# A change to a kernel

A Trainium2 kernel in raw Bass. Each change is traced through the code before it is run; then its result is given, and at the end why.

## The inputs

From the reference program:

~~~python
kernel_name = 'mk_gnn_ffn_d1_gnn_r8_6b59af'
~~~

The reference program's inputs, by name, type and shape:

~~~text
x: float32 [1250, 512]
src: int32 [20000]
dst: int32 [20000]
L0_gnn_Wq: float32 [512, 2048]
L0_gnn_bq: float32 [2048]
L0_gnn_Wk: float32 [512, 2048]
L0_gnn_bk: float32 [2048]
L0_gnn_Wv: float32 [512, 2048]
L0_gnn_bv: float32 [2048]
L0_gnn_Wskip: float32 [512, 2048]
L0_gnn_bskip: float32 [2048]
L0_gnn_Wlin: float32 [2048, 512]
L0_gnn_blin: float32 [512]
L0_gnn_gamma: float32 [512]
L0_gnn_beta: float32 [512]
L0_ffn_and_w1: float32 [160, 160]
L0_ffn_and_b1: float32 [160]
L0_ffn_and_w2: float32 [160, 160]
L0_ffn_and_b2: float32 [160]
L0_ffn_or_w1: float32 [160, 160]
L0_ffn_or_b1: float32 [160]
L0_ffn_or_w2: float32 [160, 160]
L0_ffn_or_b2: float32 [160]
L0_ffn_xor_w1: float32 [160, 160]
L0_ffn_xor_b1: float32 [160]
L0_ffn_xor_w2: float32 [160, 160]
L0_ffn_xor_b2: float32 [160]
~~~

## The kernel

This version passes the check below. Parts that the changes do not touch are left out, as marked.

~~~python
from contextlib import ExitStack
import numpy as np
import concourse.bass as bass
from concourse import mybir
F32 = mybir.dt.float32
F32R = mybir.dt.float32r
BF16 = mybir.dt.bfloat16
F16 = mybir.dt.float16
I32 = mybir.dt.int32
U16 = mybir.dt.uint16
U8 = mybir.dt.uint8
ALU = mybir.AluOpType
ACT = mybir.ActivationFunctionType
AX_X = mybir.AxisListType.X
N = 1250
E = 20000
D = 512
H = 4
P = 128
R = 128
NT = -(-N // R)
# ... lines 22 to 28 left out
NS = -(-N // P)
XW = NS * P
LAST_ROWS = N - (NS - 1) * P
SPARE = 2 * ER
RESULTS = 3
RING = 13
MARGIN = 2
SCALE = 1.0 / float(np.sqrt(D))
MASKED = 1.0e30
EPS = 1e-5
# ... lines 39 to 44 stand in the diff
LAST_G = 3 * (H - 1)
COLS = [(0, 512), (512, 512), (1024, N - 1024)]
PLANES = 6
NP = -(-N // PLANES)
# ... lines 49 to 83 left out
def graph_layer(nc, x, src, dst, weights, bias_cols, blin, gamma, beta, mlp_w1, mlp_w2, mlp_b2, out):
    mats = nc.dram_tensor("products", [2 * H, P, 2, KC, D], F32).ap()
    with ExitStack() as ctx:
        at = [(nc.sbuf_base + 511) // 512 * 512]
        sizes = {F32: 4, F32R: 4, I32: 4, BF16: 2, F16: 2, U16: 2}
        def put(name, shape, dt):
            t = nc.alloc_sbuf_tensor_at(name, shape, dt, offset=at[0])
            at[0] += (int(np.prod(shape[1:])) * sizes[dt] + 31) // 32 * 32
            return t
        def sem(name):
            return ctx.enter_context(nc.semaphore(name))
        xT_at = at[0]
        xT = [put(f"xT_{s}", [P, KC, XW], F32R) for s in ("hi", "lo")]
        first_at = at[0]
# ... lines 98 to 100 left out
        acc = put("acc", [P, NT, D], F32)
        ident = put("ident", [P, P], F32)
# ... lines 103 to 118 left out
        nib_id = put("nib_id", [P, 16], F32)
        eps_pow = put("eps_pow", [P, NT], F32)
        stats = put("stats", [P, NT, 6], F32)
        mv = put("mv", [P, NT, 2], F32)
        veps = put("veps", [P, NT], F32)
# ... lines 124 to 130 stand in the diff
        arena = at[0]
        opnd = [[put(f"opnd{i}_{s}", [P, KC, D], F32R) for s in ("hi", "lo")] for i in range(4)]
        stage = [put(f"stage{i}", [P, KC, D], F32) for i in range(2)]
# ... lines 134 to 159 left out
        rows = stage[0][0:4, 2, :]
        cd_rows = stage[1][0:2 * H].rearrange("p k n -> p (k n)")[:, 0:XW]
        assert at[0] <= nc.sbuf_usable_end, at[0] - nc.sbuf_usable_end
        at[0] = ring_at
        srow_bc = put("srow_bc", [P, D], F32)
        assert at[0] <= ring_at + 2 * RING * NP, at[0] - ring_at
        at[0] = edge_p_at
        vrow_bc = put("vrow_bc", [P, D], F32)
        assert at[0] <= edge_p_at + 2 * 4 * ET + 4 * NP, at[0] - edge_p_at
        at[0] = xT_at
        early = [put(f"early{i}", [P, KC, D], F32) for i in range(2)]
        assert at[0] <= first_at, at[0] - first_at
        at[0] = (aside_at + 31) // 32 * 32
# ... lines 173 to 181 stand in the diff
        gbuf = put("gbuf", [P, 2, KC, D], F32R)
        tT = put("tT", [P, 2, KC, T_SLOTS, P], F32R)
# ... lines 184 to 186 left out
        prob = [put(f"prob{i}", [P, N], F32) for i in range(2)]
        assert at[0] <= nc.sbuf_usable_end, at[0] - nc.sbuf_usable_end
# ... lines 189 to 206 stand in the diff
        ps_bcast = [ps_s[0:R, 2 * BANK:3 * BANK], ps_r[0:R, 1, :]]
# ... lines 208 to 217 stand in the diff
        stage_in = [sem(f"stage_in{i}") for i in range(2)]
        first_in = [[sem(f"first_in{n}_{k}") for k in range(KC)] for n in range(2)]
        first_hi, first_lo, diag_ready = sem("first_hi"), sem("first_lo"), sem("diag_ready")
        early_in = [sem(f"early_in{i}") for i in range(2)]
        prod_out = [sem(f"prod_out{i}") for i in range(KC)]
# ... lines 223 to 244 left out
        rot_done, rot_hi, rot_free = sem("rot_done"), sem("rot_hi"), sem("rot_free")
        scores_done, mask_ready, top_ready = sem("scores_done"), sem("mask_ready"), sem("top_ready")
        shift_ready, nbias_ready, exp_done = sem("shift_ready"), sem("nbias_ready"), sem("exp_done")
# ... lines 248 to 257 stand in the diff
        def raw(n):
            return early[n - 2] if n in (2, 3) else stage[n % 2]
# ... lines 260 to 264 left out
        fill = {}
        highs = {}
        for last in (False, True):
# ... lines 268 to 271 left out
            for k in range(NT + 6):
# ... lines 273 to 280 left out
                if k < 2:
                    fill[last, "y", NT - 2 + k] = c
# ... lines 283 to 291 stand in the diff
            jobs = t_jobs.get(k, []) + ([] if last else next_jobs.get(k, []))
            return [(fill[last, "t", job], *job) for job in jobs]
# ... lines 294 to 307 left out
        def rot(h, local):
            return 4 + 20 * h + local
        @block.sync
        def _(sp):
# ... lines 312 to 333 left out
            sp.dma_start(srow_bc[0:R, :], blin.partition_broadcast(R)).then_inc(blin_in, 16)
            sp.wait_ge(prod_done, 12 * H)
            for i in range(KC):
                sp.wait_ge(prod_out[i], 32 * H)
            sp.dma_start(gbuf[:].bitcast(F32), mats[0]).then_inc(g_in, 16)
            sp.dma_start(mbuf[:].bitcast(F32), mats[1]).then_inc(m_in, 16)
            with sp.Fori(0, H - 1) as h:
                sp.wait_ge(rot_done, rot(h, LAST_Y + 1))
                sp.dma_start(mbuf[:].bitcast(F32), mats[bass.ds(2 * h + 3, 1)][0]).then_inc(m_in, 16)
                sp.wait_ge(rot_done, rot(h, LAST_T + 1))
                sp.dma_start(gbuf[:].bitcast(F32), mats[bass.ds(2 * h + 2, 1)][0]).then_inc(g_in, 16)
            sp.wait_ge(rot_done, rot(H - 1, LAST_Y + 1))
            sp.dma_start(gamma_bc[0:R, :], gamma.partition_broadcast(R)).then_inc(tail_in, 16)
# ... lines 347 to 365 stand in the diff
            nc.gpsimd.iota(node_id[0:ER, :], [[1, XW]], base=0, channel_multiplier=0,
                           allow_small_or_imprecise_dtypes=True).then_inc(ids_ready, 1)
            nc.gpsimd.memset(ones[:], 1.0).then_inc(pool_step, 1)
            nc.gpsimd.memset(ident[:], 0.0).then_inc(pool_step, 1)
            nc.gpsimd.memset(sel[:], 0.0).then_inc(pool_step, 1)
            nc.gpsimd.memset(eps_pow[:], -0.5).then_inc(pool_step, 1)
# ... lines 372 to 380 left out
            nc.gpsimd.affine_select(out=sel[:, 0, :], in_=sel[:, 0, :], compare_op=ALU.is_ge, fill=1.0,
                                    base=-2, pattern=[[0, R]], channel_multiplier=1).then_inc(consts_ready, 1)
            nc.gpsimd.affine_select(out=sel[:, 1, :], in_=sel[:, 1, :], compare_op=ALU.is_ge, fill=1.0,
                                    base=1, pattern=[[0, R]], channel_multiplier=-1).then_inc(consts_ready, 1)
# ... lines 385 to 389 left out
            def link(ins):
                steps[0] += 1
                ins.then_inc(pool_step, 1)
                pool.wait_ge(pool_step, steps[0])
            def factors(t, ready):
                link(nc.gpsimd.tensor_scalar(veps[0:R, t], mv[0:R, t, 1], EPS, None, ALU.add))
                link(nc.gpsimd.tensor_tensor(rstd[0:R, t], veps[0:R, t], eps_pow[0:R, t], ALU.pow))
                link(nc.gpsimd.tensor_tensor(nmr[0:R, t], mv[0:R, t, 0], rstd[0:R, t], ALU.mult))
                nc.gpsimd.tensor_scalar(nmr[0:R, t], nmr[0:R, t], -1.0, None, ALU.mult).then_inc(ready, 1)
            for p in range(3 * H):
                for i in range(KC):
                    if p % 3 != K_PROD:
                        store_product(p, i)
# ... lines 403 to 451 stand in the diff
                for n in operands(p):
                    if n % 2 == odd:
# ... lines 454 to 461 left out
                        nc.scalar.activation(opnd[n % 4][0][:], raw(n)[:], ACT.Copy).then_inc(hi_ready[odd], 1)
# ... lines 463 to 468 left out
            def save_counts(d):
                act.wait_ge(nibbles_ready, d + 1)
                planes = count[0:R, d, :].rearrange("p (b two n) -> p two b n", two=2, n=NP)
                for half in range(2):
                    digits = nibble[half][0:R, :].bitcast(U8).rearrange("p (n b) -> p b n", b=4)
                    nc.scalar.activation(planes[:, half], digits[:, 0:PLANES // 2, :], ACT.Copy,
                                         accum_out=planesum[0:R, d, half:half + 1]).then_inc(count_saved, 1)
# ... lines 476 to 528 left out
            def mask(d):
                nc.scalar.activation(maskb[0:R, :], count[0:R, d, 0:N], ACT.Relu, scale=-MASKED,
                                     bias=big[0:R, 0:1]).then_inc(mask_ready, 1)
            def rotating_hi(h, local, kind, a):
                r = rot(h, local)
                act.wait_ge(rot_done, r + 1)
                if kind == "y":
                    nc.scalar.activation(y[:, 0, a, :], ps_r[:, local % 2, :], ACT.Copy).then_inc(rot_hi, 1)
                    return
                parts, w = t_part(*a)
                for j, c in enumerate(parts):
                    ins = nc.scalar.activation(t_slice(0, c, a[0]), t_bank(local, a[0], j), ACT.Identity,
                                               bias=g0_now[:, c:c + 1])
                ins.then_inc(rot_hi, 1)
            def pt_high(h, d, groups):
                for j in groups:
                    a, w = PT_GROUPS[j]
                    m = 3 * (NT * h + d) + j
                    act.wait_ge(pt_done, m + 1)
# ... lines 548 to 568 stand in the diff
            act.wait_ge(g0_ready, 1)
# ... lines 570 to 573 left out
            mask(0)
            def head(h, last):
                for t in range(NT - 2):
# ... lines 577 to 586 stand in the diff
                                             bias=nbias[0:R, d:d + 1]).then_inc(exp_done, 1)
# ... lines 588 to 592 left out
                    for local, g, half in side_fills(last, d):
# ... lines 594 to 603 stand in the diff
        @block.vector
        def _(dve):
            steps = [0]
            def link(ins):
                steps[0] += 1
                ins.then_inc(dve_step, 1)
                dve.wait_ge(dve_step, steps[0])
            def split_lo(p, odd):
                for n in operands(p):
                    if n % 2 == odd:
                        dve.wait_ge(hi_ready[odd], n // 2)
                        nc.vector.tensor_tensor(opnd[n % 4][1][:], raw(n)[:], opnd[n % 4][0][:].bitcast(F32),
                                                ALU.subtract).then_inc(split_ready[odd], 1)
# ... lines 617 to 640 left out
            def save_product(p, some):
                h, kind = divmod(p, 3)
                for i in some:
# ... lines 644 to 648 left out
                        nc.vector.tensor_tensor(a, wbank[bank_of("P", p, i)], a, ALU.add).then_inc(prod_free, 1)
                        continue
                    dve.wait_ge(prod_hi, 4 * (2 * h + kind) + i + 1)
                    ins = nc.vector.tensor_tensor(prod[1][:, i, :], wbank[bank_of("P", p, i)], prod[0][:, i, :].bitcast(F32),
# ... lines 653 to 714 left out
            for k in range(KC):
                diagonal = early[1][:, k, P * k:P * k + P]
                ins = nc.vector.tensor_tensor(diagonal, diagonal, ident[:], ALU.add)
# ... lines 718 to 812 left out
            def rotating_lo(h, local, kind, a, last=False):
# ... lines 814 to 820 left out
                for j, c in enumerate(parts):
                    ins = nc.vector.scalar_tensor_tensor(
# ... lines 823 to 825 left out
                ins.then_inc(rot_free, 1)
            def pt_low(h, d, groups):
                for j in groups:
# ... lines 829 to 831 left out
                    nc.vector.tensor_tensor(pT[:, 1, a:a + w, 0:R],
# ... lines 833 to 943 stand in the diff
                        dve.wait_ge(scores_done, n + 1)
# ... lines 945 to 950 left out
                        nc.vector.tensor_tensor(shift[0:R, d:d + 1], top[0:R, d:d + 1], cd_col(h, d),
                                                ALU.add).then_inc(shift_ready, 1)
# ... lines 953 to 958 stand in the diff
                        dve.wait_ge(exp_done, n + 1)
# ... lines 960 to 965 left out
                        dve.wait_ge(zcl_ready, n + 1)
# ... lines 967 to 980 stand in the diff
        @block.tensor
        def _(pe):
# ... lines 983 to 1165 left out
            def transposes(h, d, groups):
                n = NT * h + d
                pe.wait_ge(prob_ready, n + 1)
                for j in groups:
                    a, w = PT_GROUPS[j]
                    pe.wait_ge(pt_free, 3 * n + (2 if j == 2 else 1))
                    for k in range(w):
                        rows = P if a + k < NS - 1 else LAST_ROWS
                        ins = nc.tensor.transpose(ps_t[0:rows, (3 * d + j) % 2, R * k:R * k + R],
                                                  prob[d % 2][0:R, P * (a + k):P * (a + k) + rows], ident[0:R, 0:R])
                    ins.then_inc(pt_done, 1)
            def outputs(h, d):
                n = NT * h + d
                pe.wait_ge(pt_free, 3 * n + 3)
                pe.wait_ge(acc_ready, NT + n)
                if d == 0:
                    pe.wait_ge(rot_free, rot(h, LAST_Y + 1))
                for t in range(NS):
                    if t == PT_GROUPS[2][0]:
                        pe.wait_ge(pt_free, 3 * n + 4)
                    ins = mm3(ps_o[:, :], [pT[:, s, t, :] for s in range(2)],
                              [y[:, s, t, :] for s in range(2)], t == 0, t == NS - 1)
                ins.then_inc(out_ps, 1)
            pe.wait_ge(g_in, 16)
            pe.wait_ge(skip_free, NT - 1)
# ... lines 1191 to 1196 left out
            def head(h, last):
# ... lines 1198 to 1204 stand in the diff
                        for local, g, part_ in side_fills(last, d):
                            score_side(h, local, g, part_)
# ... lines 1207 to 1220 stand in the diff
                    if d != NT + 1:
                        for local, g, half in side_fills(last, d):
                            if g == 0:
                                pe.wait_ge(g_in, 16 * (h + 2))
                            score_side(h, local, g, half)
                    if d < 2:
# ... lines 1227 to 1244 stand in the diff
_INS = ["x", "src", "dst", "Wq", "Wk", "Wv", "Wlin", "Wskip", "biases", "blin", "gamma", "beta", "mlp_w1",
        "mlp_w2", "mlp_b2"]
def kernel(**inputs):
    import concourse.bacc as _bacc
    from concourse.bass_utils import run_bass_kernel_spmd as _run
    def g(name):
        return np.ascontiguousarray(inputs[name])
    def rows_first(w):
# ... lines 1253 to 1260 stand in the diff
        "dst": np.ascontiguousarray(g("dst").reshape(ET, ER).T),
# ... lines 1262 to 1266 left out
        "biases": np.ascontiguousarray(np.stack([g(f"L0_gnn_{b}") for b in ("bq", "bk", "bv", "bskip")])
                                       .reshape(4, H * KC, P).transpose(2, 0, 1)),
# ... lines 1269 to 1275 stand in the diff
    nc = _bacc.Bacc("TRN2", target_bir_lowering=False, num_devices=1)
# ... lines 1277 to 1283 left out
~~~

## The check

Each version is built for the chip and then run in the instruction-level simulator with its race detector on. The run must end, and the outputs must be finite and agree with the reference within bounds. A version can fail by a data race, a semaphore race, a deadlock, NaN or inf, wrong values, a read of memory that it has not written, or a refusal by the build. The simulator fills memory that was never written with NaN and refuses most reads of bytes that still belong to an earlier tile. The race detector takes semaphore waits and drains, with what follows from them, as order. Queue order serves between TensorE's matmuls and transposes, except in the row-tile case below; on another engine it does not order a compute instruction's write after an earlier compute instruction's read, whatever the distance. It also counts as data races, when nothing orders them, two engines on one PSUM bank and 32-partition quadrant, reads included; two matmuls from different row tiles of one tiling mode into one bank and quadrant; and two Pool instructions in which different Q7 cores both read or both write the same 16 partitions, the cores being counted from each operand's start partition. A wait on an engine's compute instruction covers its earlier compute instructions. Most reads of SBUF or PSUM bytes last written under another tensor's name are refused, padding included.

## Change 1, to the kernel above

~~~diff
--- before.py
+++ after.py
@@ -39,6 +39,10 @@
 BANK = 512
 HID = 160
 FEAT = 6
+OPS = 3
+ROW_FEAT = 2 * FEAT
+FEAT_ROWS = 3 * OPS * ROW_FEAT
+Z_LOW = 80
 ROUND = 12582912.0
 LO_HI_OUT = 80
 G_PROD, M_PROD, K_PROD = range(3)
@@ -124,7 +128,7 @@
         rstd = put("rstd", [P, NT], F32)
         nmr = put("nmr", [P, NT], F32)
         big = put("big", [P, 1], F32)
-        row_mask = put("row_mask", [3 * FEAT, 2], F32)
+        row_mask = put("row_mask", [FEAT_ROWS, 2], F32)
         g0_now = put("g0_now", [P, KC], F32)
         small = ones
         at[0] = (at[0] + 511) // 512 * 512
@@ -173,9 +177,13 @@
         x_aside = put("x_aside", [P, X_ASIDE, D], F32)
         assert at[0] <= acc_at, at[0] - acc_at
         at[0] = first_at
-        feat3 = put("feat3", [P, 2, 3 * FEAT], F32R)
-        featT = put("featT", [3 * FEAT, 2, R], F32R)
-        assert at[0] <= first_at + 2 * N, at[0] - first_at
+        feat3 = put("feat3", [P, 3, OPS, ROW_FEAT], F32R)
+        featT = put("featT", [FEAT_ROWS, R], F32R)
+        feat_hi = put("feat_hi", [P, 2, FEAT], F32R)
+        feat_lo = put("feat_lo", [P, 2, FEAT], F32R)
+        z_low = [put(f"z_low{i}", [P, Z_LOW], F32) for i in range(2)]
+        junk = put("junk", [P, D], BF16)
+        assert at[0] <= first_at + 2 * 2 * PLANES * NP, at[0] - first_at
         at[0] = arena
         tail_at = at[0]
         mbuf = put("mbuf", [P, 2, KC, D], F32R)
@@ -189,18 +197,24 @@
         at[0] = arena
         gamma_bc = put("gamma_bc", [P, D], F32)
         beta_bc = put("beta_bc", [P, D], F32)
-        w2_bc = put("w2_bc", [P, 3 * HID], F32)
-        w1_parts = put("w1_parts", [3 * FEAT, 3 * HID], F32R)
-        b2_bc = put("b2_bc", [P, 3], F32)
-        xres = put("xres", [P, D], F32)
-        xz = [put(f"xz{i}", [P, D], F32) for i in range(RESULTS)]
-        w1_raw = xz[2][0:3 * FEAT, 0:3 * HID]
+        w2_bc = put("w2_bc", [P, OPS * HID], F32)
+        w1_parts = put("w1_parts", [FEAT_ROWS, 2, OPS * HID], F32R)
+        b2_bc = put("b2_bc", [P, OPS], F32)
+        xres_at = at[0]
+        xres = [put(f"xres{i}", [P, D], F32) for i in range(2)]
+        centred = put("centred", [P, D], F32)
+        tail_end = at[0]
+        at[0] = xres_at
+        w1_raw = put("w1_raw", [FEAT_ROWS, 2, OPS * HID], F32)
+        assert at[0] <= xres_at + 2 * 4 * D
+        at[0] = tail_end
         assert at[0] <= arena + 2 * KC * D * 4, at[0] - arena
         ps_s = ctx.enter_context(nc.psum_tensor("ps_s", [P, 3 * BANK], F32))
         ps_t = ctx.enter_context(nc.psum_tensor("ps_t", [P, 2, BANK], F32))
         ps_o = ctx.enter_context(nc.psum_tensor("ps_o", [P, BANK], F32))
         ps_r = ctx.enter_context(nc.psum_tensor("ps_r", [P, 2, BANK], F32))
         wbank = [ps_t[:, 0, :], ps_t[:, 1, :], ps_o[:, :], ps_r[:, 0, :]]
+        ps_feat = ps_s[0:FEAT_ROWS, 2 * BANK + 256:2 * BANK + 256 + R]
         ps_brow = ps_r[0:4, 1, :]
         ps_uv = ps_s[0:2 * H, BANK:3 * BANK].rearrange("p (a n) -> p a n", a=2)
         ps_uvT = [ps_s[:, BANK * (1 + a):BANK * (1 + a) + KC * 2 * H] for a in range(2)]
@@ -208,10 +222,12 @@
         ps_cd = ps_s[0:R, 0:NT * 2 * H].rearrange("p (t s h) -> p t h s", s=2, h=H)
         ps_cc = ps_s[0:R, NT * 2 * H:NT * 2 * H + H]
         ps_total = ps_s[0:1, BANK:BANK + NT * SUMS]
-        s_flag = small[0:R, 80:83]
-        s_act = small[0:R, 83:84]
-        s_w = [small[0:R, 92 + 3 * i:95 + 3 * i] for i in range(2)]
-        s_gate = [small[0:R, 98 + i:99 + i] for i in range(2)]
+        s_bits, s_top, s_nib = small[0:R, 0:64], small[0:R, 64:68], small[0:R, 68:72]
+        s_w = [small[0:R, 72 + OPS * i:72 + OPS * i + OPS] for i in range(2)]
+        s_gate = [small[0:R, 78 + i:79 + i] for i in range(2)]
+        s_b2 = [small[0:R, 80 + i:81 + i] for i in range(2)]
+        s_act, s_flag, s_part = small[0:R, 82:83], small[0:R, 83:86], small[0:R, 86:89]
+        s_sel, hot = small[0:R, 90:92], small[0:R, 96:128]
         x_in, edges_in, bias_in, tail_in = sem("x_in"), sem("edges_in"), sem("bias_in"), sem("tail_in")
         blin_in = sem("blin_in")
         g_in, m_in, xres_in, out_done = sem("g_in"), sem("m_in"), sem("xres_in"), sem("out_done")
@@ -248,10 +264,13 @@
         prob_ready, zcl_ready, zinv_ready = sem("prob_ready"), sem("zcl_ready"), sem("zinv_ready")
         pt_done, pt_hi, pt_free = sem("pt_done"), sem("pt_hi"), sem("pt_free")
         out_ps, acc_ready = sem("out_ps"), sem("acc_ready")
-        h_var, h_rstd, h_norm, h_res = sem("h_var"), sem("h_rstd"), sem("h_norm"), sem("h_res")
-        z_var, z_rstd, z_norm = sem("z_var"), sem("z_rstd"), sem("z_norm")
-        rows_marked, w1_ready, gate_ready = sem("rows_marked"), sem("w1_ready"), sem("gate_ready")
-        feat_ready, z_final, o_ready = sem("feat_ready"), sem("z_final"), sem("o_ready")
+        h_mean, h_square, h_rstd = sem("h_mean"), sem("h_square"), sem("h_rstd")
+        xb_ready, res_ready = sem("xb_ready"), sem("res_ready")
+        z_mean, z_square, z_rstd, z_scale = sem("z_mean"), sem("z_square"), sem("z_rstd"), sem("z_scale")
+        rows_marked, w1_ready = sem("rows_marked"), sem("w1_ready")
+        z_low_ready, choice_ready, gate_ready = sem("z_low_ready"), sem("choice_ready"), sem("gate_ready")
+        feat_ready, featT_done, featT_ready = sem("feat_ready"), sem("featT_done"), sem("featT_ready")
+        o_scaled, o_ready = sem("o_scaled"), sem("o_ready")
         block = ctx.enter_context(nc.Block())
         def x_tile(t):
             return x_aside[0:R, t, :] if t < X_ASIDE else acc[0:R, t, :]
@@ -283,9 +302,6 @@
                     highs[last, c] = saved
                     c += 1
                     saved += 1
-                if last and 0 <= k - 4 < NT:
-                    fill[last, "feat", k - 4] = c
-                    c += 1
         LAST_Y = fill[False, "y", NT - 1]
         LAST_T = fill[False, "t", t_jobs[7][-1]]
         def side_fills(last, k):
@@ -347,19 +363,23 @@
             sp.dma_start(beta_bc[0:R, :], beta.partition_broadcast(R)).then_inc(tail_in, 16)
             sp.dma_start(w2_bc[0:R, :], mlp_w2.partition_broadcast(R)).then_inc(tail_in, 16)
             sp.dma_start(b2_bc[0:R, :], mlp_b2.partition_broadcast(R)).then_inc(tail_in, 16)
-            for i in range(3):
-                sp.dma_start(w1_raw[FEAT * i:FEAT * i + FEAT, :], mlp_w1).then_inc(tail_in, 16)
-            for t in range(NT + 4):
-                if t < NT:
-                    if t >= 1:
-                        sp.wait_ge(h_res, t)
-                    rows = min(R, N - R * t)
-                    sp.dma_start(xres[0:rows, :], x[R * t:R * t + rows, :]).then_inc(xres_in, 16)
-                if t >= 4:
-                    done = t - 4
-                    sp.wait_ge(o_ready, done + 1)
-                    rows = min(R, N - R * done)
-                    sp.dma_start(out[R * done:R * done + rows, :], acc[0:rows, done, :]).then_inc(out_done, 16)
+            sp.dma_start(w1_raw[:], mlp_w1).then_inc(tail_in, 16)
+            def load_x(t):
+                rows = min(R, N - R * t)
+                sp.dma_start(xres[t % 2][0:rows, :], x[R * t:R * t + rows, :]).then_inc(xres_in, 16)
+            def store(t):
+                rows = min(R, N - R * t)
+                sp.wait_ge(o_ready, t + 1)
+                sp.dma_start(out[R * t:R * t + rows, :], acc[0:rows, t, :]).then_inc(out_done, 16)
+            sp.wait_ge(w1_ready, 1)
+            for t in range(2):
+                load_x(t)
+            for d in range(3, NT + 5):
+                if d - 5 >= 0:
+                    store(d - 5)
+                if d - 1 < NT:
+                    sp.wait_ge(res_ready, d - 2)
+                    load_x(d - 1)
             sp.wait_ge(out_done, 16 * NT)
         @block.gpsimd
         def _(pool):
@@ -403,49 +423,59 @@
                 if p == MEASURED[-1][1][0]:
                     pool.wait_ge(ln_var, 1)
                     factors(slice(0, NT), ln_rstd)
-            pool.wait_ge(tail_in, 7 * 16)
+            pool.wait_ge(tail_in, 5 * 16)
             link(nc.gpsimd.memset(row_mask[:, 0:1], 1.0))
-            for base, way in ((-FEAT, 1), (2 * FEAT - 1, -1)):
+            for base, way in ((-OPS * ROW_FEAT, 1), (2 * OPS * ROW_FEAT - 1, -1)):
                 link(nc.gpsimd.affine_select(out=row_mask[:, 0:1], in_=row_mask[:, 0:1], compare_op=ALU.is_ge,
                                              fill=0.0, base=base, pattern=[[0, 1]], channel_multiplier=way))
             nc.gpsimd.tensor_scalar(row_mask[:, 1:2], row_mask[:, 0:1], -1.0, 1.0, ALU.mult,
                                     ALU.add).then_inc(rows_marked, 1)
+            def inverse_spread(t, square, ready):
+                link(nc.gpsimd.tensor_scalar(veps[0:R, t:t + 1], stats[0:R, t, square:square + 1], 1.0 / D, EPS,
+                                             ALU.mult, ALU.add))
+                nc.gpsimd.tensor_tensor(rstd[0:R, t:t + 1], veps[0:R, t:t + 1], eps_pow[0:R, t:t + 1],
+                                        ALU.pow).then_inc(ready, 1)
+            def h_factor(t):
+                pool.wait_ge(h_square, t + 1)
+                inverse_spread(t, 1, h_rstd)
+            def z_factors(t):
+                pool.wait_ge(z_square, t + 1)
+                inverse_spread(t, 3, z_rstd)
+                pool.wait_ge(z_rstd, t + 1)
+                nc.gpsimd.tensor_scalar(stats[0:R, t, 4:5], rstd[0:R, t:t + 1], 1.0, None, ALU.add)
+                nc.gpsimd.tensor_scalar(nmr[0:R, t:t + 1], mv[0:R, t, 1:2], rstd[0:R, t:t + 1], -1.0,
+                                        ALU.mult, ALU.mult).then_inc(z_scale, 1)
             def choice(t):
-                z, w, gate = xz[t % RESULTS], s_w[t % 2], s_gate[t % 2]
-                pool.wait_ge(z_norm, t + 1)
-                if t >= 2:
-                    pool.wait_ge(z_final, t - 1)
+                z, w = z_low[t % 2], s_w[t % 2]
+                pool.wait_ge(z_low_ready, t + 1)
                 link(nc.gpsimd.tensor_scalar(s_flag, z[0:R, 1:4], 0.5, None, ALU.is_gt))
-                nc.gpsimd.tensor_scalar(gate, z[0:R, 0:1], 0.5, 2.0, ALU.is_ge, ALU.mult)
                 nc.gpsimd.tensor_copy(w[:, 0:1], s_flag[:, 0:1])
                 link(nc.gpsimd.tensor_scalar(s_act, s_flag[:, 0:1], -1.0, 1.0, ALU.mult, ALU.add))
                 link(nc.gpsimd.tensor_tensor(w[:, 1:2], s_act, s_flag[:, 1:2], ALU.mult))
                 link(nc.gpsimd.tensor_tensor(w[:, 2:3], s_act, w[:, 1:2], ALU.subtract))
-                link(nc.gpsimd.tensor_tensor(s_act, w[:, 2:3], s_flag[:, 2:3], ALU.mult))
+                nc.gpsimd.tensor_tensor(s_act, w[:, 2:3], s_flag[:, 2:3], ALU.mult).then_inc(choice_ready, 1)
+            def gates(t):
+                z, w, gate, b2 = z_low[t % 2], s_w[t % 2], s_gate[t % 2], s_b2[t % 2]
+                pool.wait_ge(choice_ready, t + 1)
                 link(nc.gpsimd.tensor_tensor(s_act, s_act, w[:, 2:3], ALU.subtract))
+                nc.gpsimd.tensor_tensor(s_part, w, b2_bc[0:R, :], ALU.mult)
+                nc.gpsimd.tensor_scalar(gate, z[0:R, 0:1], 0.5, 2.0, ALU.is_ge, ALU.mult)
                 link(nc.gpsimd.tensor_scalar(s_act, s_act, 1.0, None, ALU.add))
-                nc.gpsimd.tensor_tensor(gate, s_act, gate, ALU.mult).then_inc(gate_ready, 1)
-            for k in range(2, NT + 5):
-                if 0 <= k - 4 < NT:
-                    choice(k - 4)
-                if 0 <= k - 5 < NT:
-                    t = k - 5
-                    pool.wait_ge(z_final, t + 1)
-                    nc.gpsimd.tensor_tensor(acc[0:R, t, :], xz[t % RESULTS][0:R, :], acc[0:R, t, :],
-                                            ALU.add).then_inc(o_ready, 1)
-                if k - 2 < NT:
-                    pool.wait_ge(xres_in, 16 * (k - 1))
-                    link(nc.gpsimd.tensor_tensor(xres[0:R, :], xres[0:R, :], beta_bc[0:R, :], ALU.add))
-                    pool.wait_ge(h_var, k - 1)
-                    factors(slice(k - 2, k - 1), h_rstd)
-                if 0 <= k - 3 < NT:
-                    pool.wait_ge(z_var, k - 2)
-                    factors(slice(k - 3, k - 2), z_rstd)
-                if k - 2 < NT:
-                    a = acc[0:R, k - 2, :]
-                    pool.wait_ge(h_norm, k - 1)
-                    link(nc.gpsimd.tensor_tensor(a, a, gamma_bc[0:R, :], ALU.mult))
-                    nc.gpsimd.tensor_tensor(a, a, xres[0:R, :], ALU.add).then_inc(h_res, 1)
+                nc.gpsimd.tensor_tensor(gate, s_act, gate, ALU.mult)
+                link(nc.gpsimd.tensor_tensor(b2, s_part[:, 0:1], s_part[:, 1:2], ALU.add))
+                nc.gpsimd.tensor_tensor(b2, b2, s_part[:, 2:3], ALU.add).then_inc(gate_ready, 1)
+            for d in range(2, NT + 4):
+                if 0 <= d - 4 < NT:
+                    z_factors(d - 4)
+                    choice(d - 4)
+                if 0 <= d - 3 < NT:
+                    h_factor(d - 3)
+                if 0 <= d - 4 < NT:
+                    gates(d - 4)
+                if d - 2 < NT:
+                    pool.wait_ge(xres_in, 16 * (d - 1))
+                    xb = xres[d % 2][0:R, :]
+                    nc.gpsimd.tensor_tensor(xb, xb, beta_bc[0:R, :], ALU.add).then_inc(xb_ready, 1)
         @block.scalar
         def _(act):
             def split_hi(p, odd):
@@ -548,21 +578,26 @@
                     nc.scalar.activation(pT[:, 0, a:a + w, 0:R],
                                          ps_t[:, (3 * d + j) % 2, 0:w * R].rearrange("p (k r) -> p k r", k=w),
                                          ACT.Copy).then_inc(pt_hi, 1)
-            def tail(k):
-                if 0 <= k - 2 < NT:
-                    t = k - 2
-                    act.wait_ge(h_rstd, t + 1)
-                    normed(acc[0:R, t, :], t, h_norm)
-            def tail_result(k):
-                if 0 <= k - 4 < NT:
-                    t = k - 4
-                    act.wait_ge(z_rstd, t + 1)
-                    if t >= RESULTS:
-                        act.wait_ge(o_ready, t - RESULTS + 1)
-                    normed(xz[t % RESULTS][0:R, :], t, z_norm)
-            def normed(dst, t, ready):
-                nc.scalar.activation(dst, acc[0:R, t, :], ACT.Identity, scale=rstd[0:R, t:t + 1],
-                                     bias=nmr[0:R, t:t + 1]).then_inc(ready, 1)
+            def h_squares(t):
+                act.wait_ge(acc_ready, NT * H + t + 1)
+                nc.scalar.activation(mv[0:R, t, 0:1], stats[0:R, t, 0:1], ACT.Copy, scale=1.0 / D).then_inc(h_mean, 1)
+                act.wait_ge(h_mean, t + 1)
+                nc.scalar.activation(junk[0:R, :], acc[0:R, t, :], ACT.Square, scale=-1.0, bias=mv[0:R, t, 0:1],
+                                     accum_out=stats[0:R, t, 1:2]).then_inc(h_square, 1)
+            def z_squares(t):
+                act.wait_ge(res_ready, t + 1)
+                nc.scalar.activation(mv[0:R, t, 1:2], stats[0:R, t, 2:3], ACT.Copy, scale=1.0 / D).then_inc(z_mean, 1)
+                act.wait_ge(z_mean, t + 1)
+                nc.scalar.activation(junk[0:R, :], acc[0:R, t, :], ACT.Square, scale=-1.0, bias=mv[0:R, t, 1:2],
+                                     accum_out=stats[0:R, t, 3:4]).then_inc(z_square, 1)
+            def scale_rows(t):
+                act.wait_ge(z_scale, t + 1)
+                act.wait_ge(z_low_ready, t + 1)
+                nc.scalar.activation(acc[0:R, t, :], acc[0:R, t, :], ACT.Identity, scale=stats[0:R, t, 4:5],
+                                     bias=nmr[0:R, t:t + 1]).then_inc(o_scaled, 1)
+            def feat_copy(t):
+                act.wait_ge(featT_done, t + 1)
+                nc.scalar.activation(featT[:], ps_feat, ACT.Copy).then_inc(featT_ready, 1)
             def take_g0(h):
                 nc.scalar.activation(g0_now[:], g0_row(h), ACT.Copy).then_inc(g0_taken, 1)
                 act.wait_ge(g0_taken, h + 1)
@@ -577,10 +612,12 @@
                     rotating_hi(h, t, "y", t)
                 for d in range(NT + 4 if last else NT + 2):
                     n = NT * h + d
-                    if last:
-                        tail_result(d)
+                    if last and 0 <= d - 4 < NT:
+                        z_squares(d - 4)
                     if 0 <= d - 2 < NT:
                         pt_high(h, d - 2, [2])
+                    if last and 0 <= d - 3 < NT:
+                        h_squares(d - 3)
                     if d < NT:
                         act.wait_ge(nbias_ready, n + 1)
                         nc.scalar.activation(prob[d % 2][0:R, :], prob[d % 2][0:R, :], ACT.Exp, scale=SCALE,
@@ -594,10 +631,11 @@
                         rotating_hi(h, local, "t", (g, half))
                     if d < 2:
                         rotating_hi(h, fill[last, "y", NT - 2 + d], "y", NT - 2 + d)
+                    if last and 0 <= d - 4 < NT:
+                        scale_rows(d - 4)
+                        feat_copy(d - 4)
                     if 0 <= d - 1 < NT:
                         pt_high(h, d - 1, [0, 1])
-                    if last:
-                        tail(d)
             with act.Fori(0, H - 1) as h:
                 head(h, False)
             head(H - 1, True)
@@ -833,111 +871,97 @@
                                             ps_t[:, (3 * d + j) % 2, 0:w * R].rearrange("p (k r) -> p k r", k=w),
                                             pT[:, 0, a:a + w, 0:R].bitcast(F32),
                                             ALU.subtract).then_inc(pt_free, 1)
-            def add_out(h, d):
+            def add_out(h, d, last):
                 n = NT * h + d
                 dve.wait_ge(out_ps, n + 1)
                 dve.wait_ge(zinv_ready, n + 1)
+                total_out = {"accum_out": stats[0:R, d, 0:1]} if last else {}
                 nc.vector.scalar_tensor_tensor(out=acc[0:R, d, :], in0=ps_o[0:R, :], scalar=zinv[0:R, d:d + 1],
-                                               in1=acc[0:R, d, :], op0=ALU.mult, op1=ALU.add).then_inc(acc_ready, 1)
+                                               in1=acc[0:R, d, :], op0=ALU.mult, op1=ALU.add,
+                                               **total_out).then_inc(acc_ready, 1)
             tails = [0]
             def chain(ins):
                 tails[0] += 1
                 ins.then_inc(tail_step, 1)
                 dve.wait_ge(tail_step, tails[0])
-            def moments(t, src, ready):
-                chain(nc.vector.bn_stats(stats[0:R, t, :], src))
-                nc.vector.bn_aggr(mv[0:R, t, :], stats[0:R, t, :]).then_inc(ready, 1)
-            s_bits = small[0:R, 0:64]
-            s_nib = small[0:R, 0:4]
-            hot = small[0:R, 0:32]
-            s_one = hot.rearrange("p (r j) -> p r j", r=2)
-            s_top = small[0:R, 64:68]
-            s_feat = small[0:R, 68:80].rearrange("p (r f) -> p r f", r=2)
-            s_y = small[0:R, 84:90].rearrange("p (r o) -> p r o", r=2)
-            s_sel = small[0:R, 90:92]
             def split_w1():
-                dve.wait_ge(tail_in, 7 * 16)
+                dve.wait_ge(tail_in, 5 * 16)
                 dve.wait_ge(rows_marked, 1)
-                chain(nc.vector.tensor_copy(w1_parts[:], w1_raw))
-                chain(nc.vector.tensor_tensor(w1_raw, w1_raw, w1_parts[:].bitcast(F32), ALU.subtract))
+                nc.vector.memset(feat_lo[0:R].bitcast(F32), 0.0)
+                chain(nc.vector.memset(feat_hi[0:R].bitcast(F32), 0.0))
+                chain(nc.vector.memset(feat_hi[0:R, :, FEAT - 1:].bitcast(F32), 1.0))
+                chain(nc.vector.tensor_copy(w1_parts[:], w1_raw[:]))
+                chain(nc.vector.tensor_tensor(w1_raw[:], w1_raw[:], w1_parts[:].bitcast(F32), ALU.subtract))
                 chain(nc.vector.tensor_scalar(w1_parts[:], w1_parts[:].bitcast(F32), row_mask[:, 1:2], None,
                                               ALU.mult))
-                nc.vector.scalar_tensor_tensor(out=w1_parts[:], in0=w1_raw, scalar=row_mask[:, 0:1],
+                nc.vector.scalar_tensor_tensor(out=w1_parts[:], in0=w1_raw[:], scalar=row_mask[:, 0:1],
                                                in1=w1_parts[:].bitcast(F32), op0=ALU.mult,
                                                op1=ALU.add).then_inc(w1_ready, 1)
+            def centre(t):
+                dve.wait_ge(h_mean, t + 1)
+                chain(nc.vector.scalar_tensor_tensor(out=centred[0:R, :], in0=acc[0:R, t, :], scalar=mv[0:R, t, 0:1],
+                                                     in1=gamma_bc[0:R, :], op0=ALU.subtract, op1=ALU.mult))
+            def residual(t):
+                dve.wait_ge(h_rstd, t + 1)
+                dve.wait_ge(xb_ready, t + 1)
+                nc.vector.scalar_tensor_tensor(out=acc[0:R, t, :], in0=centred[0:R, :], scalar=rstd[0:R, t:t + 1],
+                                               in1=xres[t % 2][0:R, :], op0=ALU.mult, op1=ALU.add,
+                                               accum_out=stats[0:R, t, 2:3]).then_inc(res_ready, 1)
             def features(t):
-                z = xz[t % RESULTS]
-                dve.wait_ge(z_norm, t + 1)
-                if t:
-                    dve.wait_ge(z_final, t)
+                z = z_low[t % 2]
+                dve.wait_ge(z_rstd, t + 1)
+                nc.vector.tensor_scalar(z[0:R, :], acc[0:R, t, 0:Z_LOW], mv[0:R, t, 1:2], rstd[0:R, t:t + 1],
+                                        ALU.subtract, ALU.mult).then_inc(z_low_ready, 1)
+                dve.wait_ge(z_low_ready, t + 1)
+                flags = z[0:R, 1:4].unsqueeze(1).broadcast_to([R, 2, 3])
                 chain(nc.vector.scalar_tensor_tensor(out=s_bits, in0=z[0:R, 16:80], scalar=0.5,
                                                      in1=bits_w[0:R, :], op0=ALU.is_gt, op1=ALU.mult))
+                nc.vector.tensor_copy(feat_hi[0:R, :, 2:5], flags)
                 chain(nc.vector.tensor_reduce(s_top, s_bits.rearrange("p (g j) -> p g j", g=4), AX_X, ALU.max))
-                nc.vector.tensor_copy(s_feat[:, :, 2:4], z[0:R, 2:4].unsqueeze(1).broadcast_to([R, 2, 2]))
                 chain(nc.vector.tensor_scalar(s_nib, s_top, -1.0, 16.0, ALU.mult, ALU.add))
-                nib = s_nib.rearrange("p (v r) -> p r v", r=2)
-                top4 = s_top.rearrange("p (v r) -> p r v", r=2)
-                nc.vector.scalar_tensor_tensor(out=s_feat[:, :, 0:2], in0=top4, scalar=0.0, in1=nib,
-                                               op0=ALU.is_gt, op1=ALU.mult)
-                nc.vector.tensor_copy(s_feat[:, :, 4:5], z[0:R, 1:2].unsqueeze(1).broadcast_to([R, 2, 1]))
-                chain(nc.vector.memset(s_feat[:, :, 5:6], 1.0))
-                for r in range(2):
-                    ins = nc.vector.tensor_copy(feat3[0:R, r, 0:2 * FEAT].rearrange("p (i f) -> p i f", i=2),
-                                                s_feat[:, r, :].unsqueeze(1).broadcast_to([R, 2, FEAT]))
-                chain(ins)
-                nc.vector.tensor_tensor(feat3[0:R, :, 2 * FEAT:], s_feat, feat3[0:R, :, 0:FEAT].bitcast(F32),
-                                        ALU.subtract).then_inc(feat_ready, 1)
-            def feat_copy(t):
-                local = fill[True, "feat", t]
-                dve.wait_ge(rot_done, rot(H - 1, local) + 1)
-                nc.vector.tensor_copy(featT[:], ps_r[0:3 * FEAT, local % 2, 0:2 * R].rearrange(
-                    "p (r n) -> p r n", r=2)).then_inc(rot_free, 1)
+                nc.vector.tensor_tensor(feat_lo[0:R, :, 2:5], flags, feat_hi[0:R, :, 2:5].bitcast(F32), ALU.subtract)
+                chain(nc.vector.scalar_tensor_tensor(out=feat_hi[0:R, :, 0:2],
+                                                     in0=s_top.rearrange("p (v r) -> p r v", r=2), scalar=0.0,
+                                                     in1=s_nib.rearrange("p (v r) -> p r v", r=2),
+                                                     op0=ALU.is_gt, op1=ALU.mult))
+                dve.wait_ge(choice_ready, t + 1)
+                hi = feat_hi[0:R].rearrange("p r f -> p (r f)").bitcast(F32)
+                lo = feat_lo[0:R].rearrange("p r f -> p (r f)").bitcast(F32)
+                w = s_w[t % 2].unsqueeze(2).broadcast_to([R, OPS, ROW_FEAT])
+                for part in range(2):
+                    nc.vector.tensor_tensor(feat3[0:R, part], hi.unsqueeze(1).broadcast_to([R, OPS, ROW_FEAT]), w,
+                                            ALU.mult)
+                nc.vector.tensor_tensor(feat3[0:R, 2], lo.unsqueeze(1).broadcast_to([R, OPS, ROW_FEAT]), w,
+                                        ALU.mult).then_inc(feat_ready, 1)
             def results(t):
-                z = xz[t % RESULTS]
                 local = fill[True, "hid", t]
                 for r in range(2):
                     dve.wait_ge(rot_done, rot(H - 1, local + r) + 1)
-                    hid = ps_r[0:R, (local + r) % 2, 0:3 * HID]
-                    for o in range(3):
-                        h_o = hid[:, HID * o:HID * o + HID]
-                        ins = nc.vector.scalar_tensor_tensor(out=h_o, in0=h_o, scalar=0.0,
-                                                             in1=w2_bc[0:R, HID * o:HID * o + HID], op0=ALU.max,
-                                                             op1=ALU.mult, accum_out=s_y[:, r, o:o + 1])
-                    ins.then_inc(rot_free, 1)
+                    hid = ps_r[0:R, (local + r) % 2, 0:OPS * HID]
+                    nc.vector.scalar_tensor_tensor(out=hid, in0=hid, scalar=0.0, in1=w2_bc[0:R, :], op0=ALU.max,
+                                                   op1=ALU.mult, accum_out=s_sel[:, r:r + 1]).then_inc(rot_free, 1)
                 dve.wait_ge(rot_free, rot(H - 1, local + 1) + 1)
-                chain(nc.vector.tensor_tensor(s_y, s_y, b2_bc[0:R, :].unsqueeze(1).broadcast_to([R, 2, 3]),
-                                              ALU.add))
                 dve.wait_ge(gate_ready, t + 1)
-                chain(nc.vector.tensor_tensor(s_y, s_y, s_w[t % 2].unsqueeze(1).broadcast_to([R, 2, 3]), ALU.mult))
-                chain(nc.vector.tensor_reduce(s_sel, s_y, AX_X, ALU.add))
-                chain(nc.vector.tensor_scalar(s_sel, s_sel, 0.0, 15.0, ALU.max, ALU.min))
-                chain(nc.vector.tensor_scalar(s_sel, s_sel, ROUND, None, ALU.add))
+                chain(nc.vector.tensor_scalar(s_sel, s_sel, s_b2[t % 2], 0.0, ALU.add, ALU.max))
+                chain(nc.vector.tensor_scalar(s_sel, s_sel, 15.0, ROUND, ALU.min, ALU.add))
                 for r in range(2):
-                    ins = nc.vector.tensor_scalar(s_one[:, r, :], nib_id[0:R, :], s_sel[:, r:r + 1],
+                    ins = nc.vector.tensor_scalar(hot[:, 16 * r:16 * r + 16], nib_id[0:R, :], s_sel[:, r:r + 1],
                                                   s_gate[t % 2], ALU.is_equal, ALU.mult)
                 chain(ins)
-                o = z[0:R, LO_HI_OUT:LO_HI_OUT + 32]
-                nc.vector.tensor_tensor(o, o, hot, ALU.add).then_inc(z_final, 1)
-            def tail(k):
-                if 0 <= k - 4 < NT:
-                    feat_copy(k - 4)
-                if 0 <= k - 2 < NT:
-                    dve.wait_ge(acc_ready, NT * H + k - 1)
-                    moments(k - 2, acc[0:R, k - 2, :], h_var)
-                if 0 <= k - 3 < NT:
-                    dve.wait_ge(h_res, k - 2)
-                    moments(k - 3, acc[0:R, k - 3, :], z_var)
+                dve.wait_ge(o_scaled, t + 1)
+                o = acc[0:R, t, LO_HI_OUT:LO_HI_OUT + 32]
+                nc.vector.tensor_tensor(o, o, hot, ALU.add).then_inc(o_ready, 1)
             for c in range(KC):
                 rotating_lo(0, c - KC, "t", (0, c, 0))
             def head(h, last):
                 for t in range(NT - 2):
                     rotating_lo(h, t, "y", t, last)
-                for d in range(NT + 6 if last else NT + 2):
+                for d in range(NT + 5 if last else NT + 2):
                     n = NT * h + d
                     if 0 <= d - 2 < NT:
                         pt_low(h, d - 2, [2])
-                    if last and 0 <= d - 5 < NT:
-                        results(d - 5)
+                    if last and 0 <= d - 3 < NT:
+                        centre(d - 3)
                     if last and 0 <= d - 4 < NT:
                         features(d - 4)
                     if d < NT:
@@ -953,6 +977,8 @@
                         dve.wait_ge(shift_ready, n + 1)
                         nc.vector.tensor_scalar(nbias[0:R, d:d + 1], cd_col(h, d), shift[0:R, d:d + 1],
                                                 SCALE, ALU.subtract, ALU.mult).then_inc(nbias_ready, 1)
+                    if last and 0 <= d - 5 < NT:
+                        results(d - 5)
                     for local, g, half in side_fills(last, d):
                         rotating_lo(h, local, "t", (g, half, h if g else h + 1), last)
                     if d < NT:
@@ -967,14 +993,14 @@
                         nc.vector.reciprocal(zinv[0:R, d:d + 1], zcl[0:R, d:d + 1]).then_inc(zinv_ready, 1)
                     if d < 2:
                         rotating_lo(h, fill[last, "y", NT - 2 + d], "y", NT - 2 + d, last)
+                    if last and 0 <= d - 3 < NT:
+                        residual(d - 3)
                     if 2 <= d < NT + 2:
-                        add_out(h, d - 2)
+                        add_out(h, d - 2, last)
                     if 0 <= d - 1 < NT:
                         pt_low(h, d - 1, [0, 1])
-                    if last:
-                        tail(d)
-                        if d == 2:
-                            split_w1()
+                    if last and d == 2:
+                        split_w1()
             with dve.Fori(0, H - 1) as h:
                 head(h, False)
             head(H - 1, True)
@@ -1198,7 +1224,7 @@
                 pe.wait_ge(m_in, 16 * (h + 1))
                 for t in range(NT - 2):
                     values(h, t, t)
-                for d in range(NT + 6 if last else NT + 2):
+                for d in range(NT + 5 if last else NT + 2):
                     if d < NT:
                         scores(h, d, [0], last)
                     if not last and d == NT + 1:
@@ -1207,14 +1233,12 @@
                     if 0 <= d - 2 < NT:
                         transposes(h, d - 2, [2])
                     if last and 0 <= d - 5 < NT:
-                        t = d - 5
+                        pe.wait_ge(w1_ready, 1)
+                        pe.wait_ge(featT_ready, d - 4)
                         for r in range(2):
-                            local = fill[True, "hid", t] + r
+                            local = fill[True, "hid", d - 5] + r
                             pe.wait_ge(rot_free, rot(h, local) - 1)
-                            if r == 0:
-                                pe.wait_ge(w1_ready, 1)
-                                pe.wait_ge(rot_free, rot(h, fill[True, "feat", t]) + 1)
-                            nc.tensor.matmul(ps_r[0:R, local % 2, 0:3 * HID], featT[:, r, :], w1_parts[:],
+                            nc.tensor.matmul(ps_r[0:R, local % 2, 0:OPS * HID], featT[:], w1_parts[:, r, :],
                                              start=True, stop=True).then_inc(rot_done, 1)
                     if d < NT:
                         scores(h, d, [1, 2], last)
@@ -1227,18 +1251,12 @@
                         values(h, fill[last, "y", NT - 2 + d], NT - 2 + d)
                     if 2 <= d < NT + 2:
                         outputs(h, d - 2)
+                    if last and 0 <= d - 4 < NT:
+                        pe.wait_ge(feat_ready, d - 3)
+                        nc.tensor.transpose(ps_feat, feat3[0:R].rearrange("p s o f -> p (s o f)").bitcast(F32),
+                                            ident[0:R, 0:R]).then_inc(featT_done, 1)
                     if 0 <= d - 1 < NT:
                         transposes(h, d - 1, [0, 1])
-                    if last and 0 <= d - 4 < NT:
-                        t = d - 4
-                        local = fill[True, "feat", t]
-                        pe.wait_ge(rot_free, rot(h, local) - 1)
-                        pe.wait_ge(feat_ready, t + 1)
-                        for r in range(2):
-                            ins = nc.tensor.transpose(ps_r[0:3 * FEAT, local % 2, R * r:R * r + R],
-                                                      feat3[0:R, r, :].bitcast(F32),
-                                                      ident[0:R, 0:R])
-                        ins.then_inc(rot_done, 1)
             with pe.Fori(0, H - 1) as h:
                 head(h, False)
             head(H - 1, True)
@@ -1253,8 +1271,11 @@
         return np.ascontiguousarray(w.reshape(H, KC, P, D).transpose(0, 2, 1, 3))
     ops = ("and", "or", "xor")
     w1 = [g(f"L0_ffn_{o}_w1") for o in ops]
-    feats = [np.concatenate([w1[i][r] for i in range(3)]) for r in (0, 1, 44, 45, 46)]
-    feats.append(np.concatenate([g(f"L0_ffn_{o}_b1") for o in ops]))
+    b1 = [g(f"L0_ffn_{o}_b1") for o in ops]
+    feats = np.zeros((3, OPS, 2, FEAT, 2, OPS, HID), np.float32)
+    for o in range(OPS):
+        for r in range(2):
+            feats[:, o, r, :, r, o, :] = np.stack([w1[o][i] for i in (0, 1, 46, 44, 45)] + [b1[o]])
     arrays = {
         "x": g("x"),
         "src": np.ascontiguousarray(g("src").reshape(ET, ER).T),
@@ -1269,7 +1290,7 @@
         "blin": g("L0_gnn_blin"),
         "gamma": g("L0_gnn_gamma"),
         "beta": g("L0_gnn_beta"),
-        "mlp_w1": np.stack(feats),
+        "mlp_w1": feats.reshape(FEAT_ROWS, 2, OPS * HID),
         "mlp_w2": np.concatenate([g(f"L0_ffn_{o}_w2")[:, 64] for o in ops]),
         "mlp_b2": np.stack([g(f"L0_ffn_{o}_b2")[64] for o in ops]),
     }
~~~

### Trace

1. Hunks in order.
- Constants: OPS=3, ROW_FEAT=12, FEAT_ROWS=108, Z_LOW=80.
- Buffers: `row_mask` grows to 108 rows. `feat3`, `featT`, `feat_hi`, `feat_lo`, `z_low` and `junk` sit at `first_at`. `xres` becomes two buffers, with `centred` and `w1_raw` in the arena.
- PSUM: `ps_feat` is `ps_s[0:108, 1280:1408]`.
- Scalars in `small` are re-cut. New semaphores cover mean, square, z_low, choice, featT and o_scaled. The "feat" rotating fill goes.
- SP: one w1 load, then alternating `xres` loads and stores.
- Pool: powers, choice, gates, beta added to x.
- ACT: squares, row scaling, `feat_copy`.
- DVE: accumulated sums, `centre`, `residual`, `features`, `results`.
- PE: hidden matmuls with `featT` as the stationary operand, and one transpose into `ps_feat`.
- Host: block-shaped `mlp_w1`.

2. Space. The arena takes 4096 (gamma, beta) + 1920 + 3840 + 32 + 4096 (`xres`) + 2048 = 16032 bytes, against 2*4*512*4 = 16384. `w1_raw` takes 3840 of the 4096 bytes of `xres`. The `first_at` group takes 448+512+64+64+640+1024 = 2752, against 4*6*209 = 5016. All three asserts hold.

3. `w1_raw` against `xres`. SP waits `w1_ready` before the first `load_x`, and `w1_ready` is on the last DVE reader of `w1_raw`. For t=9 only 98 rows load into `xres[1]`; the remaining rows hold t=7's sum, written under the same name. Closed.

4. `xres` slots. At SP d=3, `wait_ge(res_ready, 1)` precedes loading x tile 2 into slot 0, which residual(0) has finished reading. The last load, d=10, waits res_ready 8, so residual(7) has left slot 1. Pool waits `xres_in` 16*(d-1). At most two loads could be outstanding, at the start: could 16 be met by a mixture of tile 0 and tile 1? Pool at d=2 waits 16 with both loads in flight. The Trainium skill's DMA page says two DMAs in flight sharing one semaphore can satisfy a wait early. That is a possible further fault, unless hidden code separates them; the removed code loaded one x tile at a time. The printed SP lines issue `load_x(0)` and `load_x(1)` with no wait between, both on `xres_in`. Both transfers span 128 partitions. This is a first suspicion about order.

5. Does the pipeline make progress? At d=4, ACT z_squares(0) needs res_ready 1, from DVE d=3. Pool then gives z_rstd, z_scale and choice; DVE features(0) gets z_rstd 1 and choice_ready 1, the latter after its own z_low_ready. PE transposes after feat_ready 1 and ACT copies after featT_done 1. At d=5, PE's hidden matmuls need featT_ready 1, and DVE results(0) needs gate_ready 1 and o_scaled 1. SP d=5 stores tile 0 after o_ready 1, then loads tile 4 after res_ready 3; residual(3) at d=6 needs only tile 3, loaded at SP d=4. At d=14, results(9) ends with o_ready 10. No cycle.

6. Can features(t) overwrite `feat3` under PE's transpose of t-1? Take d=12, where no pt_low remains. ACT runs feat_copy(7) after featT_done 8, then z_squares(8), then Pool gives z_rstd 9, for which DVE waits. PE's transpose 7 is therefore complete. The link holds.

7. `featT`: feat_copy(t) follows featT_done t+1, and PE issues that transpose after the hidden matmuls of t-1, which the wait covers. `junk` is rewritten only after a wait on `h_mean` or `z_mean`, whose instruction follows the earlier ACT square. Both are ordered.

8. Which bank is `ps_feat` in? `ps_s` has three banks of 512 columns. Columns 1280 to 1407 lie in bank 2, and COLS gives scores columns 1024 to 1249, the same bank. The columns are disjoint, but 108 rows touch all four quadrants. The Trainium skill's PSUM page makes a collision a matter of bank and quadrant, with disjoint columns included. Three pairs need order while d is 4 to 9.

9. ACT read of `ps_feat` against PE scores of d+1. PE at d+1 waits `featT_ready` (d+1)-4 = d-3 before `scores(h, d, [1, 2], last)`. That is feat_copy(d-4), so this pair is ordered.

10. ACT read against the DVE score read. feat_copy(d-4) comes after Exp, which waits `nbias_ready` n+1. `nbias` follows the DVE work after scores_done, so this pair is ordered too.

11. PE transpose against the DVE score read at the same d. DVE order is pt_low(d-2,[2]), centre, features(d-4) with `feat_ready`, and only then `dve.wait_ge(scores_done, n + 1)` and the consumption of scores. The reading lines are left out, but Exp takes its input from `prob`, which Pool cannot fill from PSUM and ACT does not fill in the printed lines, so DVE reads `ps_s`. PE waits `feat_ready` d-3 and transposes, and that increment precedes the read.

12. Does another PE wait cover it? At d=9, h=3, n=39: outputs(7) has local n=37 and waits pt_free 114 and 115, given by pt_low(7,[0,1]) at DVE d=8 and pt_low(7,[2]) at the head of d=9. It also waits acc_ready 47, from add_out(6) at DVE d=8. The hidden matmuls wait rot_free for fills released by results(3) at DVE d=8. `transposes(h, d-1, [0,1])` stands after the `ps_feat` transpose. None follows the read of scores 9.

13. Could side fills serve? Several at one d would wait for a release that DVE makes after reading scores. The line `t_jobs[7][-1]` names the last current-head T fill at k=7, and the last head has no next_jobs. On that reading d=8 and d=9 have no side fill, so nothing orders the pair there. PE writes bank 2 while DVE may be reading it.

14. Weighing: shapes, spaces and progress hold. The transpose into bank 2 is unordered with DVE's score read in the last head. The double load on `xres_in` is a second, later-ranked concern, possible as an early pass of the wait. The forecast is a data race, in the form of a PSUM bank conflict.

Verdict before the run: it fails with a data race (chance of passing: 16 in 100).

### Result

The version failed with a semaphore race.

~~~text
SemaphoreRace: Pool (I-404) waits for semaphore $107 xres_in >= 16, which can be met by SP (I-263) (incremented it to 16) and also by SP (I-264) (incremented it to 32): on hardware the wait may pass after either.
~~~

## Trying a fix

Step 4 found it: `load_x(0)` and `load_x(1)` both raise `xres_in` unordered, so I-404's wait for 16 has two sources, I-263 and I-264. Each `xres` slot needs its own count. Steps 11 to 13's bank-2 conflict also needs a PE wait, on `nbias_ready`.

~~~diff
--- before.py
+++ after.py
@@ -231,5 +231,6 @@
         x_in, edges_in, bias_in, tail_in = sem("x_in"), sem("edges_in"), sem("bias_in"), sem("tail_in")
         blin_in = sem("blin_in")
-        g_in, m_in, xres_in, out_done = sem("g_in"), sem("m_in"), sem("xres_in"), sem("out_done")
+        g_in, m_in, out_done = sem("g_in"), sem("m_in"), sem("out_done")
+        xres_in = [sem(f"xres_in{i}") for i in range(2)]
         stage_in = [sem(f"stage_in{i}") for i in range(2)]
         first_in = [[sem(f"first_in{n}_{k}") for k in range(KC)] for n in range(2)]
@@ -367,5 +368,5 @@
             def load_x(t):
                 rows = min(R, N - R * t)
-                sp.dma_start(xres[t % 2][0:rows, :], x[R * t:R * t + rows, :]).then_inc(xres_in, 16)
+                sp.dma_start(xres[t % 2][0:rows, :], x[R * t:R * t + rows, :]).then_inc(xres_in[t % 2], 16)
             def store(t):
                 rows = min(R, N - R * t)
@@ -474,5 +475,5 @@
                     gates(d - 4)
                 if d - 2 < NT:
-                    pool.wait_ge(xres_in, 16 * (d - 1))
+                    pool.wait_ge(xres_in[d % 2], 16 * (d // 2))
                     xb = xres[d % 2][0:R, :]
                     nc.gpsimd.tensor_tensor(xb, xb, beta_bc[0:R, :], ALU.add).then_inc(xb_ready, 1)
@@ -1254,4 +1255,6 @@
                     if last and 0 <= d - 4 < NT:
                         pe.wait_ge(feat_ready, d - 3)
+                        if d < NT:
+                            pe.wait_ge(nbias_ready, NT * h + d + 1)
                         nc.tensor.transpose(ps_feat, feat3[0:R].rearrange("p s o f -> p (s o f)").bitcast(F32),
                                             ident[0:R, 0:R]).then_inc(featT_done, 1)
~~~

Tile t waits for 16 * (t // 2 + 1) on its slot's semaphore. The slot's next load follows `res_ready` t + 1, hence `xb_ready` and Pool's wait, so no uncounted increment is unordered. PE's new wait needs only DVE work whose PE inputs are issued earlier, so no cycle shows; it likely follows every DVE read of the scores, though those lines are left out. A hidden use of `xres_in` or another fault masked by the first message remains the risk. Chance of passing: 77 in 100.

The patched version passed the check.

The pass confirms the repair of the load race: a semaphore per `xres` slot cures it, and both loads may still overlap. The run, not made on a chip, does not show that the added PE wait was needed. The first cause says the conflict "needs a PE wait"; that rests on left-out score reads and side fills. The wait holds the transpose until `nbias_ready`, giving up any overlap with DVE's work up to there.

## Why change 1 failed

The deciding rule comes from the Trainium skill's DMA page: each DMA engine posts its own +1, so two DMAs in flight on one semaphore can pass a wait early. The next wait, for 32, had the same weakness: tile 2 is issued after `res_ready` 1, which does not show that tile 1 has landed. The old kernel kept one load in flight, since `sp.wait_ge(h_res, t)` preceded each later load and followed Pool's wait. On a chip Pool could add beta to rows of `xres[0]` that have not landed (not run).

The trace in hindsight. Step 4 found the exact pair, then weakened it with "a possible further fault, unless hidden code separates them". The two `load_x` calls stand in a printed loop with no wait between, and Pool's wait for 16 is printed, so nothing hidden could intervene. Step 14 then ranked it "second, later-ranked". The checker objects to missing order, so the fault does not depend on unlucky timing, and Pool's d=2 wait comes before the first `ps_feat` transpose at d=4. That would have made the forecast a semaphore race. Step 4 also confines the overlap to the start, but tile 2 can be in flight beside tile 1, and later pairs likewise.

Steps 8 to 13, on the PE transpose against DVE's read of the scores bank, are neither confirmed nor refuted. The first run stopped with the other message, and the patched version ran only with a PE wait on that pair. The conflict is likely for the last score tiles, though step 13 infers the side fills from left-out lines. The space sums in step 2 and the counts 114, 115 and 47 in step 12 recount correctly.

To carry over. When one DMA buffer becomes two and loads are issued ahead, check every increment that a wait does not count: it must be ordered after the wait, or after the increments that the wait counts. A semaphore per slot gives this when the slot's next load is issued after the wait for its last one. A wait that counts one load while a later one on the same semaphore is ordered after neither is a definite fault, not a timing risk. A wait that counts every load on the semaphore, as the one for `5 * 16` on `tail_in` does, is sound.
